# A change to a kernel

A Trainium2 kernel in raw Bass. Each change is traced through the code before it is run; then its result is given, and at the end why.

## The inputs

From the reference program:

~~~python
kernel_name = 'mk_adaln_d1_jaxref_r4_51b11c'
_drawn_inputs = setup_inputs
def setup_inputs(seed: int=0):
    np.random.seed(seed)
    _w = jnp.asarray
    def _L0_attn_setup():
        import jax, jax.numpy as jnp
        import numpy as np
        EMBED_DIM = 256
        NUM_HEADS = 16
        HEAD_DIM = EMBED_DIM // NUM_HEADS
        key = jax.random.key(seed)
        k1, k2, k3, k4 = jax.random.split(key, 4)
        B, S, D = (2, 512, EMBED_DIM)
        x = jax.random.normal(k1, (B, S, D), dtype=jnp.float32)
        xpos = jax.random.randint(k2, (B, S), 0, 512, dtype=jnp.int32)
        qkv_w = jax.random.normal(k3, (3 * D, D), dtype=jnp.float32) * D ** (-0.5)
        proj_w = jax.random.normal(k4, (D, D), dtype=jnp.float32) * D ** (-0.5)
        proj_b = jnp.zeros((D,), dtype=jnp.float32)
        return {'x': x, 'xpos': xpos, 'qkv_w': qkv_w, 'proj_w': proj_w, 'proj_b': proj_b}
    _L0_attn_in = _L0_attn_setup()
    def _L0_ffn_setup():
        import jax, jax.numpy as jnp
        import numpy as np
        B, T, D, H, R, N = (16, 256, 256, 64, 64, 8)
        key = jax.random.key(seed)
        ks = jax.random.split(key, 8)
        s = lambda k, shape, fan: jax.random.normal(k, shape, jnp.float32) / np.sqrt(fan)
        return {'x': jax.random.normal(ks[0], (B, T, D), jnp.float32), 'W_base': s(ks[1], (D, D), D), 'b_base': jnp.zeros((D,), jnp.float32), 'W_enc': s(ks[2], (N, D, H), D), 'b_enc': jnp.zeros((N, H), jnp.float32), 'W_dec': s(ks[3], (N, H, D), H), 'b_dec': jnp.zeros((N, D), jnp.float32), 'W_down': s(ks[4], (N, D, R), D), 'b_down': jnp.zeros((N, R), jnp.float32), 'W_up': s(ks[5], (N, R, D), R), 'b_up': jnp.zeros((N, D), jnp.float32), 'connected_idx': jnp.arange(N, dtype=jnp.int32)}
    _L0_ffn_in = _L0_ffn_setup()
    _L0_c = _w((lambda *s: np.random.randn(*s).astype(np.float32) * 0.05)(4, 256))
    _L0_wmod = _w((lambda *s: np.random.randn(*s).astype(np.float32) * 0.05)(256, 6 * 256) * 256 ** (-0.5))
    _d = {'L0_attn_x': _L0_attn_in['x'], 'L0_attn_xpos': _L0_attn_in['xpos'], 'L0_attn_qkv_w': _L0_attn_in['qkv_w'], 'L0_attn_proj_w': _L0_attn_in['proj_w'], 'L0_attn_proj_b': _L0_attn_in['proj_b'], 'L0_ffn_W_base': _L0_ffn_in['W_base'], 'L0_ffn_b_base': _L0_ffn_in['b_base'], 'L0_ffn_W_enc': _L0_ffn_in['W_enc'], 'L0_ffn_b_enc': _L0_ffn_in['b_enc'], 'L0_ffn_W_dec': _L0_ffn_in['W_dec'], 'L0_ffn_b_dec': _L0_ffn_in['b_dec'], 'L0_ffn_W_down': _L0_ffn_in['W_down'], 'L0_ffn_b_down': _L0_ffn_in['b_down'], 'L0_ffn_W_up': _L0_ffn_in['W_up'], 'L0_ffn_b_up': _L0_ffn_in['b_up'], 'L0_ffn_connected_idx': _L0_ffn_in['connected_idx'], 'L0_c': _L0_c, 'L0_wmod': _L0_wmod}
    _x0 = _d['L0_attn_x']
    _d['L0_attn_x'] = jax.random.normal(jax.random.fold_in(jax.random.key(seed), 1), (4, 1024, 256), dtype=_x0.dtype)
    del _x0
    return _d
def setup_inputs(seed=0):
    import zlib
    import numpy as np
    out = dict(_drawn_inputs(seed))
    spreads = {'L0_attn_proj_b': (0.0, 0.565),
     'L0_ffn_b_base': (0.0, 0.316),
     'L0_ffn_b_enc': (0.0, 0.1),
     'L0_ffn_b_dec': (0.0, 0.1),
     'L0_ffn_b_down': (0.0, 0.472),
     'L0_ffn_b_up': (0.0, 0.343)}
    factors = {'L0_attn_qkv_w': 2.818, 'L0_attn_proj_w': 2.766}
    for name, (base, spread) in spreads.items():
        noise = np.random.default_rng([zlib.crc32(name.encode()), seed]).standard_normal(out[name].shape)
        drawn = base * np.exp(spread * noise) if base else spread * noise
        out[name] = jnp.asarray(drawn.astype(out[name].dtype))
    for name, factor in factors.items():
        out[name] = (out[name] * factor).astype(out[name].dtype)
    return out
~~~

## The kernel

This version passes the check below. Parts that the changes do not touch are left out, as marked.

~~~python
from contextlib import ExitStack
import concourse.bass as bass
from concourse import mybir
F = mybir.dt.float32
R = mybir.dt.float32r
I32 = mybir.dt.int32
U32 = mybir.dt.uint32
ACT = mybir.ActivationFunctionType
ALU = mybir.AluOpType
AX = mybir.AxisListType
NB, T, D = 4, 1024, 256
NH, HD = 16, 16
NE, H = 8, 64
# ... lines 14 to 29 stand in the diff
    def emit(self, eng):
        seen = {}
        for after, fn, sem in self.ops:
            for s, n in after:
# ... lines 34 to 37 left out
            if sem is not None:
                ins.then_inc(sem, 1)
class Landing:
    def __init__(self, sem):
        self.sem, self.n = sem, 0
    def ev(self):
        return (self.sem, self.n)
def adaln_block(nc, x, wqkvT, wpT, pb, wbase, bbase, wenc, benc, bencc, wdec, wdecT, bdecT,
                wdown, bdown, wup, bup, cidx, cT, wmod, consts, out):
    ctx = ExitStack()
    with ctx:
        def sb(name, shape, dt=F):
            return ctx.enter_context(nc.sbuf_tensor(name, shape, dt))
        def sem(name):
            return ctx.enter_context(nc.semaphore(name))
        pM = ctx.enter_context(nc.psum_tensor("pM", [128, 2, 512], F))
        pE = ctx.enter_context(nc.psum_tensor("pE", [128, NEB, 512], F))
        pO = ctx.enter_context(nc.psum_tensor("pO", [128, 512], F))
        pX = ctx.enter_context(nc.psum_tensor("pX", [128, 5 - NEB, 512], F))
        modd = nc.dram_tensor("modd", [NB, 6 * D], F, kind="Internal").ap()
        QO = sb("QO", [128, 2, 4, T], R)
        KO = sb("KO", [128, 2, 4, T], R)
        V = sb("V", [128, 2, 8, NH, HD + 1])
        P = sb("P", [128, 2, 4, 512])
        hi = sb("hi", [128, T], R)
        lo = sb("lo", [128, T], R)
        osb = sb("osb", [128, 512])
        Atok = sb("Atok", [128, 8, D])
        xin = sb("xin", [128, 2, D])
        h1T = sb("h1T", [128, 2, T])
        h2T = sb("h2T", [128, 2, T])
        x2 = sb("x2", [128, 8, D])
        X = sb("X", [128, 8, D + 2])
# ... lines 71 to 76 left out
        wbg = sb("wbg", [128, 2, D])
# ... lines 78 to 84 left out
        bc = sb("bc", [128, 4, D])
        pbb = sb("pbb", [128, D])
        nbe = sb("nbe", [128, 512])
        cst = sb("cst", [128, 138])
        cT_s = sb("cT_s", [128, 2, NB])
# ... lines 90 to 98 stand in the diff
        nh = sb("nh", [128, 8])
        mx = sb("mx", [128, 2, 16, 2])
        mxc = sb("mxc", [128, 16])
        mhl = sb("mhl", [128, 2, 32])
        mh = sb("mh", [128, 16], R)
# ... lines 104 to 117 left out
        be = sb("be", [128, 4, 8])
        bec = sb("bec", [128, 4])
# ... lines 120 to 126 left out
        ident = cst[:, 0:128]
        bmask = cst[:, 128:130]
        iota8 = cst[0:1, 130:138]
        wmod_s = Hb[:, 0:6, :].rearrange("p a b -> p (a b)").rearrange("p (c n) -> p c n", c=2)
        wdT_s = Hb[:, 6:8, :]
        AT = Hb[:, 0:4, :].rearrange("p a b -> p (a b)").rearrange("p (c n) -> p c n", c=2)
        gt = Atok[0:NB, 0:4, :].rearrange("p (a b) n -> p a b n", a=2)
        modr = X[0:NB, :, :].rearrange("p a b -> p (a b)")
# ... lines 135 to 146 stand in the diff
                self.t, self.ev, self.held, self.at = t, None, False, 0
            def free(self, ev):
                self.ev, self.held = ev, False
        banks = [Bank(pX[:, i, :]) for i in range(5 - NEB)]
        spare = [Bank(pM[:, i, :]) for i in range(2)] + [Bank(pE[:, i, :]) for i in range(NEB)]
        turn = [0]
        use = {"banks": banks + spare}
        def grab():
            bk = min((x for x in use["banks"] if not x.held), key=lambda x: x.at)
            turn[0] += 1
# ... lines 157 to 171 stand in the diff
                dma("w0", wd[:, :, 0:D], wdec.rearrange("(c p) n -> p c n", p=128)),
                dma("w1", wdT_s, wdecT.rearrange("(c p) n -> p c n", p=128)),
                dma("w2", bec[:, :], bencc),
                dma("w3", bdT[:, :, :], bdecT.rearrange("(c p) n -> p c n", p=128)),
# ... lines 176 to 185 left out
        ev_nh = pool.do(lambda e: e.memset(nh[:, :], -0.5))
# ... lines 187 to 189 left out
        ev_pone = pool.do(lambda e: e.memset(pf, 1.0), ev_vone)
        for half in (0, 1):
            for slot in (0, 1):
                ev_kone = dma("kone", KO[64 * half + QC:64 * half + QM, slot, :, :].bitcast(F), pf, ev_pone)
        ev_po = dve.do(lambda e: e.memset(pO[:, :], 0.0))
        c8 = cT_s[:, :, :].rearrange("p a b -> p (a b)")
        e1 = act.do(lambda e: e.activation(sg[:, 0, :], c8, ACT.Exp, scale=-1.0), ev_cT)
# ... lines 197 to 282 stand in the diff
            for _ in range(n):
                while moving:
                    try:
                        next(moving[0])
                        break
                    except StopIteration:
                        moving.pop(0)
        e_done = {}
        def qk_group(b, o, w, half):
            def f():
                bk = grab()
                r0 = 256 * w + 128 * o
                for c in range(2):
                    a = mm(bk.t[:, :], wqkv_s[:, c, r0:r0 + 128], h1T[:, c, 512 * half:512 * half + 512],
                           ev_wqkv, *after(bk.ev), h1_ready[b][2 * half + 1], start=c == 0, stop=c == 1,
                           inc=c == 1)
                    if c == 0:
                        yield
# ... lines 301 to 329 stand in the diff
        def v_group(b, k):
            def f():
                bk = grab()
                for t in range(2):
                    for c in range(2):
                        tt = 2 * k + t
# ... lines 336 to 347 left out
        m_last = {}
        m_rows = {}
        mx_free = [None, None]
        def operand(buf, gi, j, rows, sl):
            base = 64 * (j % 2)
            return buf[base:base + rows, (gi // 2) % 2, 2 * (gi % 2) + j // 2, sl]
        def m_tile(i):
            hq, k = divmod(i, 32)
            gi, c = divmod(hq, 2)
            k, kh = divmod(k, 2)
# ... lines 358 to 376 stand in the diff
            bk = grab()
            gi, c = divmod(hq, 2)
# ... lines 379 to 393 stand in the diff
            gi, u = divmod(U, 16)
            c, kb = divmod(u, 8)
            s = e_count[0] % NEB
# ... lines 397 to 403 stand in the diff
            last["E"][s] = g
            exp_ev[U] = g
        def pv(U):
            gi, u = divmod(U, 16)
# ... lines 408 to 420 left out
        at_ev = {}
        def o_turn(U):
            bk = grab()
            gi, u = divmod(U, 16)
            c, b, g = u // 8, gi // 4, gi % 4
            for k in range(4):
                a = tr(bk.t[:, 128 * k:128 * k + 128], osb[:, 128 * k:128 * k + 128], ident,
                       last["osb_in"], *after(bk.ev), inc=k == 3)
            last["osb"] = a
            v = bk.t[:, :].rearrange("p (k j e) -> p k j e", k=4, j=4)
            a = dve.do(lambda e: e.reciprocal(rec[:, :, :], v[:, :, :, HD]), a)
# ... lines 432 to 441 stand in the diff
                c, th = k // 2, k % 2
                for t in range(4):
                    a = tr(bk.t[:, 128 * t:128 * t + 128], Atok[:, 4 * th + t, 128 * c:128 * c + 128], ident,
                           last["Atok"], *after(bk.ev), inc=t == 3)
                at_ev[(b, k)] = a
                a = act.do(lambda e: e.activation(AT[:, c, 512 * th:512 * th + 512], bk.t[:, :], ACT.Copy),
                           *after(a, st.get("Hread"), st.get("setup")))
                bk.free(a)
                st["AT"] = a
            return f
        def prep(b):
# ... lines 453 to 460 stand in the diff
                            *after(st["bc"], st["w"][4], st.get("proj")))
                a = pool.do(lambda e: e.tensor_tensor(bc[:, 0, :], pbb[:, :], bc[:, 0, :], ALU.mult), a,
                            st["w"][7])
                pool.do(lambda e: e.tensor_tensor(wbg[:, :, :], wb_s[:, :, :], gb, ALU.mult), st["w"][5],
                        *after(st.get("outmm")))
                for t in range(8):
                    st["x2"] = pool.do(lambda e, t=t: e.tensor_tensor(x2[:, t, :], x2[:, t, :], bc[:, 0, :],
                                                                      ALU.add), ev, a)
            return f
        def proj(b, k):
            def f():
                bk = grab()
                for t in range(2):
                    for c in range(2):
                        tt = 2 * k + t
                        a = mm(bk.t[:, 256 * t:256 * t + 256], AT[:, c, 128 * tt:128 * tt + 128], wpg[:, c, :],
                               st["AT"], st["x2"], *after(bk.ev), start=c == 0, stop=c == 1,
                               inc=c == 1 and t == 1)
                    if t == 0:
                        yield
                st["proj"] = a
                sl = x2[:, 2 * k:2 * k + 2, :]
                a = dve.do(lambda e: e.tensor_tensor(sl, bk.t[:, :].rearrange("p (t n) -> p t n", t=2), sl,
                                                     ALU.add), a)
# ... lines 485 to 501 stand in the diff
                evs = []
                for t in (2 * k, 2 * k + 1):
                    if t % 2:
# ... lines 505 to 511 stand in the diff
                        out=X[:, t, 0:D], in0=X[:, t, 0:D], scalar=rs2[:, 1, t:t + 1], in1=bc[:, 1, :],
                        op0=ALU.mult, op1=ALU.add), evs[i])
                st[("X", k)] = a
                for t in (2 * k, 2 * k + 1):
# ... lines 516 to 521 left out
        def x_turn(b, k):
            def f():
                bk = grab()
                c, th = k % 2, k // 2
                for t in range(4):
                    a = tr(bk.t[:, 128 * t:128 * t + 128], X[:, 4 * th + t, 128 * c:128 * c + 128], ident,
# ... lines 528 to 534 stand in the diff
        def enc(b, t):
            def f():
                bk = grab()
                for c in range(2):
                    a = mm(bk.t[:, :], h2T[:, c, 128 * t:128 * t + 128], wenc_s[:, c, :], st[("h2T", t // 4)],
                           st["w"][6], *after(bk.ev), start=c == 0, stop=c == 1, inc=c == 1)
                    if c == 0:
                        yield
                a = dve.do(lambda e: e.tensor_tensor(Hb[:, t, :], bk.t[:, :], nbe[:, :], ALU.max),
                           *after(a, st["nbe"], st["proj"], st.get("Hread")))
                bk.free(a)
                st["H"] = a
            return f
        def gram_c(b, p):
            def f():
                bk = grab()
                for t in range(8):
                    a = mm(bk.t[:, 0:D + 2], Hb[:, t, 128 * p:128 * p + 128], X[:, t, :], st["H"], *after(bk.ev),
                           st["xone"], start=t == 0, stop=t == 7, inc=t == 7)
                    if t in (1, 3, 5):
                        yield
                st["Xread"] = a
                a = dve.do(lambda e: e.tensor_tensor_reduce(junk[:, :], bk.t[:, 0:D + 2], wd[:, p, :], 1.0, 0.0,
                                                            ALU.mult, ALU.add, accC[:, p:p + 1]),
                           *after(a, st["wd"], st.get("junk"), st.get("acc_read")))
                bk.free(a)
                st["junk"] = a
            return f
        def gram_a(b, p):
            def f():
                bk = grab()
                for t in range(8):
                    a = mm(bk.t[:, 0:128], Hb[:, t, 128 * p:128 * p + 128], Hb[:, t, 128 * p:128 * p + 128],
                           st["H"], *after(bk.ev), start=t == 0, stop=t == 7, inc=t == 7)
                    if t == 3:
                        yield
                st["Hread"] = a
                a = dve.do(lambda e: e.tensor_tensor_reduce(junk[:, 0:128], bk.t[:, 0:128], ww[:, p, :], 1.0, 0.0,
                                                            ALU.mult, ALU.add, accA[:, p:p + 1]),
                           *after(a, st["ww"], st.get("junk"), st.get("acc_read")))
                bk.free(a)
                st["junk"] = a
# ... lines 577 to 618 left out
        def fetch(b):
            def f():
                vals = {}
                def dyn(place, dst, src, *evs):
                    if place not in places:
                        places[place] = Landing(sem("d_" + place))
                    p = places[place]
                    p.n += 16
                    sp.do(lambda e: e.dma_start(dst, src(vals["v"])).then_inc(p.sem, 16), *evs, inc=False)
# ... lines 628 to 645 left out
        def mid_mm(b, half):
            def f():
                bk = grab()
                for c in range(2):
                    a = mm(bk.t[0:H, :], wdn[:, c, :], h2T[:, c, 512 * half:512 * half + 512], st["sel"],
                           *after(bk.ev), start=c == 0, stop=c == 1, inc=c == 1)
                    if c == 0:
                        yield
                st["midmm"] = a
                a = act.do(lambda e: e.activation(mid[0:H, :], bk.t[0:H, :], ACT.Relu, bias=bdn[:, 0:1]),
                           *after(a, st.get("outmm")))
                bk.free(a)
# ... lines 658 to 672 stand in the diff
                    if t == 0:
                        yield
                st["outmm"] = a
                sl = x2[:, 2 * k:2 * k + 2, :]
                a = dve.do(lambda e: e.tensor_tensor(sl, bk.t[:, :].rearrange("p (t n) -> p t n", t=2), sl,
                                                     ALU.add), a)
                bk.free(a)
                st["x2_out"] = dma("out", out.rearrange("b (t p) d -> b p t d", p=128)[b, :, 2 * k:2 * k + 2, :],
                                   sl, a)
# ... lines 682 to 690 stand in the diff
                    a = mm(bk.t[:, 8 * c:8 * c + 8], wd[:, p, 128 * c:128 * c + 128], be[:, p, :], g,
                           st["w"][0], *after(bk.ev), start=p == 0, stop=p == 3, inc=p == 3)
            a = dve.do(lambda e: e.tensor_tensor(bT[:, :, :], bk.t[:, 0:16].rearrange("p (c n) -> p c n", c=2),
# ... lines 694 to 701 left out
        def setup_b():
# ... lines 703 to 738 left out
        def at(U, *fs):
            plan.setdefault(U, []).extend(fs)
        def ln1_at(b, k, U):
            at(U, ln1_load(b, k))
            at(U + 2, ln1_stats(b, k))
            at(U + 3, ln1_norm(b, k))
            at(U + 5, ln1_turn(b, k))
# ... lines 746 to 763 stand in the diff
                    at(B + u, enc(q, t))
                for p, (u, v) in enumerate(((27, 30), (31, 35), (36, 39), (40, 45))):
                    at(B + u, gram_c(q, p))
# ... lines 767 to 782 stand in the diff
                at(B + 33, qk_group(b + 1, 0, 0, 0))
                at(B + 34, qk_group(b + 1, 0, 0, 1))
                at(B + 42, qk_group(b + 1, 0, 1, 0))
                at(B + 43, qk_group(b + 1, 0, 1, 1))
# ... lines 787 to 803 stand in the diff
        def m_some(n):
            nonlocal m_next
            for _ in range(n):
# ... lines 807 to 820 stand in the diff
                while going:
                    try:
                        next(going[0])
                        break
                    except StopIteration:
                        going.pop(0)
        def pieces(fs):
            for f in fs:
                g = f()
# ... lines 830 to 847 stand in the diff
                    step()
            if U:
                pv(U - 1)
        pv(NU - 1)
        for bk, ev in zip(spare, last["M"] + last["E"]):
            bk.ev = ev
        use["banks"] = banks + spare
        o_turn(NU - 1)
        for U in sorted(k for k in plan if k >= NU):
# ... lines 857 to 863 stand in the diff
            sp.emit(e)
        @block.tensor
        def _(e):
            pe.emit(e)
        @block.vector
        def _(e):
            dve.emit(e)
        @block.scalar
        def _(e):
            act.emit(e)
        @block.gpsimd
        def _(e):
# ... lines 876 to 907 left out
~~~

## The check

Each version is built for the chip and then run in the instruction-level simulator with its race detector on. The run must end, and the outputs must be finite and agree with the reference within bounds. A version can fail by a data race, a semaphore race, a deadlock, NaN or inf, wrong values, a read of memory that it has not written, or a refusal by the build. The simulator fills memory that was never written with NaN and refuses most reads of bytes that still belong to an earlier tile.

## Change 1, to the kernel above

~~~diff
--- before.py
+++ after.py
@@ -14,16 +14,16 @@
 QC = 48
 QM = QC + 2
 NEB = 3
-LA = 4
-MD = 1
-MV = 1
-MJ = 2
+LA = 5
+LB = 10
+SLACK, SLIP = 0.9, 0.3
 UB = 64
 EPS = 1e-5
 class Queue:
     def __init__(self, sem):
-        self.sem, self.n, self.ops = sem, 0, []
-    def do(self, fn, *after, inc=True):
+        self.sem, self.n, self.ops, self.work = sem, 0, [], 0.0
+    def do(self, fn, *after, inc=True, cost=0.25):
+        self.work += cost
         self.n += inc
         self.ops.append((after, fn, self.sem if inc else None))
         return (self.sem, self.n)
@@ -90,9 +90,9 @@
         sg = sb("sg", [128, 3, 2 * NB])
         modT = sb("modT", [128, 4, NB])
         ones = sb("ones", [128, 8])
-        st1 = sb("st1", [128, 2, 6])
-        mv1 = sb("mv1", [128, 2, 2])
-        rs1 = sb("rs1", [128, 2, 2])
+        st1 = sb("st1", [128, 4, 2, 6])
+        mv1 = sb("mv1", [128, 4, 2, 2])
+        rs1 = sb("rs1", [128, 4, 2, 2])
         st2 = sb("st2", [128, 8, 6])
         mv2 = sb("mv2", [128, 8, 2])
         rs2 = sb("rs2", [128, 2, 8])
@@ -135,12 +135,12 @@
         pe, act, dve, pool = (Queue(sem(n)) for n in ("s_pe", "s_act", "s_dve", "s_pool"))
         sp = Queue(None)
         places = {}
-        def dma(place, dst, src, *after):
+        def dma(place, dst, src, *after, q=None):
             if place not in places:
                 places[place] = Landing(sem("d_" + place))
             p = places[place]
             p.n += 16
-            sp.do(lambda e: e.dma_start(dst, src).then_inc(p.sem, 16), *after, inc=False)
+            (q or sp).do(lambda e: e.dma_start(dst, src).then_inc(p.sem, 16), *after, inc=False)
             return p.ev()
         class Bank:
             def __init__(self, t):
@@ -157,15 +157,75 @@
             bk.held, bk.at = True, turn[0]
             return bk
         def mm(outp, lhsT, rhs, *after, start=True, stop=True, inc=True, skip=False):
+            cost = rhs.shape[-1] / 2400 * (1 if rhs.dtype == R else 4 if outp.shape[0] > 32 else 1)
             return pe.do(lambda e: e.matmul(outp, lhsT, rhs, start=start, stop=stop,
-                                            skip_group_check=skip), *after, inc=inc)
+                                            skip_group_check=skip), *after, inc=inc, cost=cost)
         def tr(outp, in_, idn, *after, inc=True):
-            return pe.do(lambda e: e.transpose(outp, in_, idn), *after, inc=inc)
+            return pe.do(lambda e: e.transpose(outp, in_, idn), *after, inc=inc, cost=0.11)
+        x_tiles = x.rearrange("b (t p) d -> b p t d", p=128)
+        def after(*evs):
+            return [e for e in evs if e is not None]
+        st, last = {}, {}
+        h1_ready = [[None] * 4 for _ in range(NB)]
+        h1_read = [None]
+        xin_free = [None]
+        def tokens(b, k):
+            return xin[:, :, :] if b else x2[:, 2 * k:2 * k + 2, :]
+        def ln1_load(b, k):
+            def f():
+                last["xin", k] = dma(f"xin{b and 4 or k}", tokens(b, k), x_tiles[b, :, 2 * k:2 * k + 2, :],
+                                     *after(xin_free[0] if b else None))
+            return f
+        def ln1_stats(b, k):
+            def f():
+                x = tokens(b, k)
+                for t in range(2):
+                    a = dve.do(lambda e, t=t: e.bn_stats(st1[:, k, t, :], x[:, t, :]), last["xin", k])
+                    if t == 0:
+                        yield
+                for t in range(2):
+                    a = dve.do(lambda e, t=t: e.bn_aggr(mv1[:, k, t, :], st1[:, k, t, :]), a)
+                a = pool.do(lambda e: e.tensor_scalar(rs1[:, k, 0, :], mv1[:, k, :, 1], EPS, None, ALU.add), a,
+                            ev_nh)
+                last["rs1", k] = pool.do(lambda e: e.tensor_tensor(rs1[:, k, 1, :], rs1[:, k, 0, :], nh[:, 0:2],
+                                                                   ALU.pow), a)
+            return f
+        def ln1_norm(b, k):
+            def f():
+                x = tokens(b, k)
+                q = pool if b else dve
+                for t in range(2):
+                    last["xn", k] = q.do(lambda e, t=t: e.tensor_scalar(
+                        x[:, t, :], x[:, t, :], mv1[:, k, t, 0:1], rs1[:, k, 1, t:t + 1], ALU.subtract,
+                        ALU.mult), last["rs1", k])
+            return f
+        def ln1_turn(b, k):
+            def f():
+                x = tokens(b, k)
+                bk = grab()
+                for c in range(2):
+                    for t in range(2):
+                        a = tr(bk.t[:, 256 * c + 128 * t:256 * c + 128 * t + 128],
+                               x[:, t, 128 * c:128 * c + 128], ident, last["xn", k], ev_cst, *after(bk.ev),
+                               inc=c == 1 and t == 1)
+                if b:
+                    xin_free[0] = a
+                else:
+                    st["x2_read"] = a
+                for c in range(2):
+                    g = act.do(lambda e, c=c: e.activation(
+                        h1T[:, c, 256 * k:256 * k + 256], bk.t[:, 256 * c:256 * c + 256], ACT.Identity,
+                        bias=modT[:, c, b:b + 1], scale=modT[:, 2 + c, b:b + 1]),
+                        *after(a, ev_modT, h1_read[0]))
+                bk.free(g)
+                h1_ready[b][k] = g
+            return f
         ev_cst = dma("cst", cst[:, :], consts)
         ev_cT = dma("cT", cT_s[:, :, :], cT.rearrange("(c p) b -> p c b", p=128))
-        x_tiles = x.rearrange("b (t p) d -> b p t d", p=128)
-        ev_xin = dma("xin", xin[:, :, :], x_tiles[0, :, 0:2, :])
-        ev_wmod = dma("wmod", wmod_s, wmod.rearrange("(c p) n -> p c n", p=128))
+        wmod_c = wmod.rearrange("(c p) n -> p c n", p=128)
+        ev_wmod = [dma("wmod0", wmod_s[:, :, 0:512], wmod_c[:, :, 0:512])]
+        for k in range(4):
+            ln1_load(0, k)()
         ev_wqkv = dma("wqkv", wqkv_s[:, :, :], wqkvT.rearrange("(c p) n -> p c n", p=128))
         def load_ffn_weights():
             evs = [
@@ -197,86 +257,46 @@
         e2 = dve.do(lambda e: e.tensor_scalar(sg[:, 1, :], sg[:, 0, :], 1.0, None, ALU.add), e1)
         e3 = dve.do(lambda e: e.reciprocal(sg[:, 2, :], sg[:, 1, :]), e2)
         e4 = dve.do(lambda e: e.tensor_tensor(sg[:, 0, :], sg[:, 2, :], c8, ALU.mult), e3)
-        mod_ev = []
-        for j in range(3):
+        mod_ev = {}
+        def mod_mm(j):
             bk = grab()
             for c in range(2):
                 ev = mm(bk.t[0:NB, :], sg[:, 0, NB * c:NB * c + NB],
-                        wmod_s[:, c, 512 * j:512 * j + 512], e4, ev_wmod, start=c == 0, stop=c == 1,
-                        inc=c == 1)
-            mod_ev.append(act.do(lambda e, j=j, bk=bk: e.activation(modr[:, 512 * j:512 * j + 512],
-                                                                    bk.t[0:NB, :], ACT.Copy), ev))
-            bk.free(mod_ev[-1])
+                        wmod_s[:, c, 512 * j:512 * j + 512], e4, ev_wmod[min(j, 1)], *after(bk.ev),
+                        start=c == 0, stop=c == 1, inc=c == 1)
+            mod_ev[j] = act.do(lambda e: e.activation(modr[:, 512 * j:512 * j + 512], bk.t[0:NB, :],
+                                                      ACT.Copy), ev)
+            bk.free(mod_ev[j])
+        mod_mm(0)
         evc = dve.do(lambda e: e.tensor_scalar(modr[:, 256:512], modr[:, 256:512], 1.0, None, ALU.add), mod_ev[0])
-        evb = dve.do(lambda e: e.tensor_scalar(modr[:, 1024:1280], modr[:, 1024:1280], 1.0, None, ALU.add),
-                     mod_ev[2])
-        evg = []
-        for k, o in ((0, 512), (1, 1280)):
-            a = dve.do(lambda e, k=k, o=o: e.tensor_scalar(gt[:, k, 0, :], modr[:, o:o + 256], 0.0, 2.0,
-                                                           ALU.is_ge, ALU.mult), mod_ev[2])
-            a = dve.do(lambda e, k=k, o=o: e.scalar_tensor_tensor(
-                out=gt[:, k, 1, :], in0=modr[:, o:o + 256], scalar=-1.0, in1=modr[:, o:o + 256],
-                op0=ALU.mult, op1=ALU.max))
-            a = dve.do(lambda e, k=k: e.tensor_scalar(gt[:, k, 1, :], gt[:, k, 1, :], 0.25, None, ALU.max), a)
-            evg.append(dve.do(lambda e, k=k, o=o: e.scalar_tensor_tensor(
-                out=modr[:, o:o + 256], in0=gt[:, k, 0, :], scalar=-1.0, in1=gt[:, k, 1, :],
-                op0=ALU.add, op1=ALU.mult), a))
-        ev_modd = dma("modd", modd, modr[:, 0:6 * D], evc, evb, *evg)
         bk0 = grab()
         for k in range(4):
             evt = tr(bk0.t[:, NB * k:NB * k + NB], modr[:, 128 * k:128 * k + 128], ident[0:NB, 0:NB],
                      evc, ev_cst, inc=k == 3)
         ev_modT = dve.do(lambda e: e.tensor_copy(modT[:, :, :].rearrange("p a b -> p (a b)"), bk0.t[:, 0:16]), evt)
         bk0.free(ev_modT)
-        last = {"P": [ev_kone] * 2, "M": None, "pO": ev_po,
-                "hilo_in": None, "xin": ev_xin}
-        def after(*evs):
-            return [e for e in evs if e is not None]
-        h1_ready = [[None] * 4 for _ in range(NB)]
-        h1_read = [None]
-        xin_free = [None]
-        def ln1_load(b, k):
-            def f():
-                if (b, k) != (0, 0):
-                    last["xin"] = dma("xin", xin[:, :, :], x_tiles[b, :, 2 * k:2 * k + 2, :],
-                                      *after(xin_free[0]))
-            return f
-        def ln1_stats(b, k):
-            def f():
-                for t in range(2):
-                    a = dve.do(lambda e, t=t: e.bn_stats(st1[:, t, :], xin[:, t, :]), last["xin"])
-                    if t == 0:
-                        yield
-                for t in range(2):
-                    a = dve.do(lambda e, t=t: e.bn_aggr(mv1[:, t, :], st1[:, t, :]), a)
-                a = pool.do(lambda e: e.tensor_scalar(rs1[:, 0, :], mv1[:, :, 1], EPS, None, ALU.add), a, ev_pone)
-                a = pool.do(lambda e: e.tensor_tensor(rs1[:, 1, :], rs1[:, 0, :], nh[:, 0:2], ALU.pow), a)
-                last["rs1"] = a
-            return f
-        def ln1_norm(b, k):
-            def f():
-                for t in range(2):
-                    last["xn"] = pool.do(lambda e, t=t: e.tensor_scalar(
-                        xin[:, t, :], xin[:, t, :], mv1[:, t, 0:1], rs1[:, 1, t:t + 1], ALU.subtract,
-                        ALU.mult), last["rs1"])
-            return f
-        def ln1_turn(b, k):
-            def f():
-                bk = grab()
-                for c in range(2):
-                    for t in range(2):
-                        a = tr(bk.t[:, 256 * c + 128 * t:256 * c + 128 * t + 128],
-                               xin[:, t, 128 * c:128 * c + 128], ident, last["xn"], *after(bk.ev),
-                               inc=c == 1 and t == 1)
-                xin_free[0] = a
-                for c in range(2):
-                    g = act.do(lambda e, c=c: e.activation(
-                        h1T[:, c, 256 * k:256 * k + 256], bk.t[:, 256 * c:256 * c + 256], ACT.Identity,
-                        bias=modT[:, c, b:b + 1], scale=modT[:, 2 + c, b:b + 1]),
-                        *after(a, ev_modT, h1_read[0]))
-                bk.free(g)
-                h1_ready[b][k] = g
-            return f
+        def mod_rest():
+            mod_mm(1)
+            yield
+            mod_mm(2)
+            yield
+            evb = dve.do(lambda e: e.tensor_scalar(modr[:, 1024:1280], modr[:, 1024:1280], 1.0, None, ALU.add),
+                         mod_ev[2])
+            evg = []
+            for k, o in ((0, 512), (1, 1280)):
+                a = dve.do(lambda e, k=k, o=o: e.tensor_scalar(gt[:, k, 0, :], modr[:, o:o + 256], 0.0, 2.0,
+                                                               ALU.is_ge, ALU.mult), mod_ev[1], mod_ev[2])
+                a = dve.do(lambda e, k=k, o=o: e.scalar_tensor_tensor(
+                    out=gt[:, k, 1, :], in0=modr[:, o:o + 256], scalar=-1.0, in1=modr[:, o:o + 256],
+                    op0=ALU.mult, op1=ALU.max))
+                a = dve.do(lambda e, k=k: e.tensor_scalar(gt[:, k, 1, :], gt[:, k, 1, :], 0.25, None, ALU.max), a)
+                evg.append(dve.do(lambda e, k=k, o=o: e.scalar_tensor_tensor(
+                    out=modr[:, o:o + 256], in0=gt[:, k, 0, :], scalar=-1.0, in1=gt[:, k, 1, :],
+                    op0=ALU.add, op1=ALU.mult), a))
+            st["gt"] = evg[-1]
+            st["modd"] = dma("modd", modd, modr[:, 0:6 * D], evc, evb, *evg)
+        last.update({"P": [ev_kone] * 2, "M": None, "pO": ev_po,
+                "hilo_in": [None, None]})
         oct_ready = {}
         moving = []
         def move(n):
@@ -301,29 +321,36 @@
                 h1_read[0] = a
                 cs = slice(512 * half, 512 * half + 512)
                 sc = 0.25 if w == 0 else 1.0
-                a = act.do(lambda e: e.activation(hi[:, cs], bk.t[:, :], ACT.Copy, scale=sc),
-                           *after(a, last["hilo_in"]))
-                a = dve.do(lambda e: e.scalar_tensor_tensor(out=lo[:, cs], in0=bk.t[:, :], scalar=sc,
-                                                            in1=hi[:, cs].bitcast(F), op0=ALU.mult,
+                hi_, lo_ = hi, lo
+                if (b, o, w) == (0, 0, 1):
+                    hi_, lo_ = h2T[:, 0, :].bitcast(R), h2T[:, 1, :].bitcast(R)
+                else:
+                    assert half or not moving
+                a = act.do(lambda e: e.activation(hi_[:, cs], bk.t[:, :], ACT.Copy, scale=sc),
+                           *after(a, *last["hilo_in"]))
+                a = dve.do(lambda e: e.scalar_tensor_tensor(out=lo_[:, cs], in0=bk.t[:, :], scalar=sc,
+                                                            in1=hi_[:, cs].bitcast(F), op0=ALU.mult,
                                                             op1=ALU.subtract), a)
                 bk.free(a)
                 if half == 1:
                     slot = (2 * b + o) % 2
                     dst = KO if w else QO
-                    parts = (hi, lo, hi) if w else (hi, hi, lo)
+                    parts = (hi_, lo_, hi_) if w else (hi_, hi_, lo_)
                     n = 2 * b + o
                     evs = after(a, ev_kone, e_done.get(n - 2))
-                    def copies():
-                        for h in range(8):
+                    def copies(g):
+                        for h in range(4 * g, 4 * g + 4):
                             for r in range(3):
                                 p0 = 64 * (h % 2) + 16 * r
-                                ev = dma(f"op{w}{slot}", dst[p0:p0 + 16, slot, h // 2, :].bitcast(F),
-                                         parts[r][16 * h:16 * h + 16, :].bitcast(F), *evs)
-                                if h == 7 and r == 2:
-                                    last["hilo_in"] = ev
-                                    oct_ready[(n, w)] = ev
+                                first = n == 0 and w
+                                ev = dma(f"op{w}{slot}{g}" + "p" * first, dst[p0:p0 + 16, slot, h // 2, :].bitcast(F),
+                                         parts[r][16 * h:16 * h + 16, :].bitcast(F), *evs,
+                                         q=pool if first else sp)
                                 yield
-                    moving.append(copies())
+                        oct_ready[(2 * n + g, w)] = ev
+                        if hi_ is hi:
+                            last["hilo_in"][g] = ev
+                    moving.extend((copies(0), copies(1)))
             return f
         v_ready = {}
         pv_done = {}
@@ -358,19 +385,18 @@
             j, qb = divmod(k, 4)
             s = i % 2
             q0 = 512 * c + 128 * qb
-            n = gi // 2
             a = mm(pM[:, s, :], operand(QO, gi, j, QC, slice(q0, q0 + 128)),
                    operand(KO, gi, j, QC, slice(512 * kh, 512 * kh + 512)), *after(last["M"][s]),
-                   oct_ready[(n, 0)], oct_ready[(n, 1)])
+                   oct_ready[(gi, 0)], oct_ready[(gi, 1)])
             g = dve.do(lambda e: e.tensor_reduce(mx[:, hq % 2, k:k + 1, kh], pM[:, s, :], AX.X, ALU.max,
-                                                 negate=True), *after(a, mx_free[hq % 2]))
+                                                 negate=True), *after(a, mx_free[hq % 2]), cost=0.62)
             last["M"][s] = g
             if i % 32 == 31:
                 v = mx[:, hq % 2, :, :]
                 a = dve.do(lambda e: e.tensor_tensor(mxc[:, :], v[:, :, 0], v[:, :, 1], ALU.min), g)
-                a = dve.do(lambda e: e.tensor_copy(mh[:, :], mxc[:, :]), a)
-                dve.do(lambda e: e.tensor_copy(mhl[:, hq % 2, 0:16], mh[:, :].bitcast(F)), a)
-                m_last[hq] = dve.do(lambda e: e.tensor_tensor(mhl[:, hq % 2, 16:32], mxc[:, :],
+                a = pool.do(lambda e: e.tensor_copy(mh[:, :], mxc[:, :]), a)
+                pool.do(lambda e: e.tensor_copy(mhl[:, hq % 2, 0:16], mh[:, :].bitcast(F)), a)
+                m_last[hq] = pool.do(lambda e: e.tensor_tensor(mhl[:, hq % 2, 16:32], mxc[:, :],
                                                               mh[:, :].bitcast(F), ALU.subtract), a)
                 mx_free[hq % 2] = m_last[hq]
         def m_turn(hq):
@@ -379,15 +405,14 @@
             a = tr(bk.t[0:32, 0:128], mhl[:, hq % 2, :], ident, m_last[hq], *after(bk.ev))
             mx_free[hq % 2] = a
             a = act.do(lambda e: e.activation(mT[:, hq % 2, :], bk.t[0:32, 0:128], ACT.Copy),
-                       *after(a, m_rows.get(hq - 2)))
+                       *after(a, *(m_rows.get((hq - 2, j)) for j in range(4))))
             bk.free(a)
-            for r in range(2):
-                for j in range(4):
+            for j in range(4):
+                for r in range(2):
                     p0 = 64 * (j % 2) + QC + r
                     dst = QO[p0:p0 + 1, (gi // 2) % 2, 2 * (gi % 2) + j // 2, 512 * c:512 * c + 512]
-                    ev = dma(f"m{hq % 2}", dst.rearrange("p (a b) -> p a b", a=4).bitcast(F),
+                    m_rows[(hq, j)] = dma(f"m{hq % 2}{j}", dst.rearrange("p (a b) -> p a b", a=4).bitcast(F),
                              mT[16 * r + 4 * j:16 * r + 4 * j + 4, hq % 2, :], a)
-            m_rows[hq] = ev
         e_count = [0]
         exp_ev = {}
         def e_tile(U, j):
@@ -397,7 +422,7 @@
             e_count[0] += 1
             a = mm(pE[:, s, :], operand(KO, gi, j, QM, slice(128 * kb, 128 * kb + 128)),
                    operand(QO, gi, j, QM, slice(512 * c, 512 * c + 512)),
-                   *after(m_rows[2 * gi + c], last["E"][s], oct_ready[(gi // 2, 0)], oct_ready[(gi // 2, 1)]))
+                   *after(m_rows[(2 * gi + c, j)], last["E"][s], oct_ready[(gi, 0)], oct_ready[(gi, 1)]))
             e_done[gi // 2] = a
             g = act.do(lambda e: e.activation(P[:, U % 2, j, :], pE[:, s, :], ACT.Exp),
                        *after(a, last["P"][U % 2]))
@@ -432,10 +457,9 @@
             dst = Atok[:, 4 * c:4 * c + 4, 64 * g:64 * g + 64].rearrange("p k (j e) -> p k j e", j=4)
             a = dve.do(lambda e: e.tensor_tensor(
                 dst, v[:, :, :, 0:HD], rec[:, :, :].unsqueeze(3).to_broadcast([128, 4, 4, HD]), ALU.mult),
-                *after(a, at_ev.get((b - 1, 3))))
+                *after(a, at_ev.get((b - 1, 3)), st["gt"]))
             bk.free(a)
             last["Atok"] = a
-        st = {}
         def at_turn(b, k):
             def f():
                 bk = grab()
@@ -453,8 +477,8 @@
             def f():
                 for k, o in enumerate((512, 768, 1024, 1280)):
                     st["bc"] = dma("bc", bc[:, k, :], modd[b:b + 1, o:o + 256].to_broadcast([128, 256]),
-                                   *after(ev_modd, st.get("bc_read")))
-                ev = dma("x2", x2[:, :, :], x_tiles[b], *after(st.get("x2_out")))
+                                   *after(st["modd"], st.get("bc_read")))
+                ev = dma("x2", x2[:, :, :], x_tiles[b], *after(st.get("x2_out"), st["x2_read"]))
                 ga = bc[:, 0:1, :].to_broadcast([128, 2, D])
                 gb = bc[:, 3:4, :].to_broadcast([128, 2, D])
                 a = pool.do(lambda e: e.tensor_tensor(wpg[:, :, :], wp_s[:, :, :], ga, ALU.mult),
@@ -485,17 +509,19 @@
                 bk.free(a)
                 for t in range(2):
                     yield
-                    st["st2"] = dve.do(lambda e, t=t: e.bn_stats(st2[:, 2 * k + t, :], x2[:, 2 * k + t, :]), a)
-            return f
-        def ln2_stats(b):
-            def f():
-                a = st["st2"]
-                for t in range(8):
-                    a2 = dve.do(lambda e, t=t: e.bn_aggr(mv2[:, t, :], st2[:, t, :]), a)
-                a = pool.do(lambda e: e.tensor_scalar(rs2[:, 0, :], mv2[:, :, 1], EPS, None, ALU.add), a2)
-                st["rs2"] = pool.do(lambda e: e.tensor_tensor(rs2[:, 1, :], rs2[:, 0, :], nh[:, :], ALU.pow), a)
-                if b == 0:
-                    st["xone"] = pool.do(lambda e: e.memset(X[:, :, D:D + 2], 1.0), ev_modd, evt)
+                    st[("st2", k)] = dve.do(lambda e, t=t: e.bn_stats(st2[:, 2 * k + t, :], x2[:, 2 * k + t, :]), a)
+            return f
+        def ln2_stats(b, k):
+            def f():
+                if (b, k) == (0, 0):
+                    st["xone"] = pool.do(lambda e: e.memset(X[:, :, D:D + 2], 1.0), st["modd"], evt)
+                t0 = 2 * k
+                for t in (t0, t0 + 1):
+                    a = dve.do(lambda e, t=t: e.bn_aggr(mv2[:, t, :], st2[:, t, :]), st[("st2", k)])
+                a = pool.do(lambda e: e.tensor_scalar(rs2[:, 0, t0:t0 + 2], mv2[:, t0:t0 + 2, 1], EPS, None,
+                                                      ALU.add), a)
+                st[("rs2", k)] = pool.do(lambda e: e.tensor_tensor(rs2[:, 1, t0:t0 + 2], rs2[:, 0, t0:t0 + 2],
+                                                                   nh[:, 0:2], ALU.pow), a)
             return f
         def ln2_norm(b, k):
             def f():
@@ -505,7 +531,7 @@
                         yield
                     evs.append(dve.do(lambda e, t=t: e.scalar_tensor_tensor(
                         out=X[:, t, 0:D], in0=x2[:, t, :], scalar=mv2[:, t, 0:1], in1=bc[:, 2, :],
-                        op0=ALU.subtract, op1=ALU.mult), *after(st["rs2"], st["bc"], st.get("Xread"), ev_modd, evt)))
+                        op0=ALU.subtract, op1=ALU.mult), *after(st[("rs2", k)], st["bc"], st.get("Xread"), st["modd"], evt)))
                 for i, t in enumerate((2 * k, 2 * k + 1)):
                     yield
                     a = dve.do(lambda e, t=t: e.scalar_tensor_tensor(
@@ -528,7 +554,7 @@
                            st[("X", 2 * th + t // 2)], *after(bk.ev), inc=t == 3)
                 a = act.do(lambda e: e.activation(h2T[:, c, 512 * th:512 * th + 512], bk.t[:, :], ACT.Identity,
                                                   accum_out=xbar[:, c, th:th + 1]),
-                           *after(a, st.get("outmm"), st.get("Lmm")))
+                           *after(a, st.get("outmm"), st.get("Lmm"), oct_ready[(0, 1)], oct_ready[(1, 1)]))
                 bk.free(a)
                 st[("h2T", th)] = a
             return f
@@ -658,15 +684,23 @@
                 st["mid"] = a
                 st["relu"] = a
             return f
+        def out_base(k, t, bk):
+            tt = 2 * k + t
+            for c in range(2):
+                mm(bk.t[:, 256 * t:256 * t + 256], h2T[:, c, 128 * tt:128 * tt + 128], wbg[:, c, :],
+                   *after(bk.ev), st["x2"], start=c == 0, stop=False, inc=False)
+            return bk
+        def base_first():
+            for k in range(4):
+                st[("base", k)] = out_base(k, 0, grab())
         def out_mm(b, k):
             def f():
-                bk = grab()
+                bk = st.pop(("base", k), None) or out_base(k, 0, grab())
                 for t in range(2):
                     tt = 2 * k + t
                     o = bk.t[:, 256 * t:256 * t + 256]
-                    for c in range(2):
-                        mm(o, h2T[:, c, 128 * tt:128 * tt + 128], wbg[:, c, :], *after(bk.ev), st["x2"],
-                           start=c == 0, stop=False, inc=False)
+                    if t:
+                        out_base(k, 1, bk)
                     m0 = 128 * (tt % 4)
                     a = mm(o, mid[0:H + 1, m0:m0 + 128], wug[:, :], st["mid"], st["wug"], ev_mid1,
                            start=False, inc=t == 1)
@@ -682,9 +716,9 @@
             return f
         def setup_a():
             bk = grab()
-            a = dve.do(lambda e: e.memset(be[:, :, :], 0.0))
+            a = pool.do(lambda e: e.memset(be[:, :, :], 0.0))
             for p in range(4):
-                g = dve.do(lambda e, p=p: e.tensor_scalar(be[:, p, 2 * p:2 * p + 2], bmask, bec[:, p:p + 1],
+                g = pool.do(lambda e, p=p: e.tensor_scalar(be[:, p, 2 * p:2 * p + 2], bmask, bec[:, p:p + 1],
                                                           None, ALU.mult), a, st["w"][2], ev_cst)
             for c in range(2):
                 for p in range(4):
@@ -746,18 +780,27 @@
         for b in range(NB + 1):
             B = UB * b
             if b < NB:
-                at(B + 0, qk_group(b, 1, 0, 0))
-                at(B + 1, qk_group(b, 1, 0, 1))
-                at(B + 8, qk_group(b, 1, 1, 0))
-                at(B + 9, qk_group(b, 1, 1, 1))
+                d = 0
+                if b == 0:
+                    at(2, mod_rest)
+                    at(5, setup_a)
+                    at(7, setup_b)
+                    at(10, setup_c)
+                at(B + d, qk_group(b, 1, 0, 0))
+                at(B + d + 1, qk_group(b, 1, 0, 1))
+                at(B + d + 8, qk_group(b, 1, 1, 0))
+                at(B + d + 9, qk_group(b, 1, 1, 1))
             if b >= 1:
                 q = b - 1
-                at(B + 2, at_turn(q, 0), at_turn(q, 1), at_turn(q, 2), at_turn(q, 3))
+                at(B + 2, at_turn(q, 2), at_turn(q, 3))
                 for k, u in enumerate((3, 5, 6, 7)):
                     at(B + u, proj(q, k))
-                at(B + 10, ln2_stats(q))
+                    if q == NB - 1 and k:
+                        at(B + u, ln2_stats(q, k - 1), ln2_norm(q, k - 1))
                 for k in range(4):
-                    at(B + 11 + k + k // 2, ln2_norm(q, k))
+                    if q < NB - 1 or k == 3:
+                        at(B + 10 + k + k // 2, ln2_stats(q, k))
+                        at(B + 11 + k + k // 2, ln2_norm(q, k))
                 for k, u in enumerate((14, 14, 18, 18)):
                     at(B + u, x_turn(q, k))
                 for t, u in enumerate((17, 18, 19, 20, 21, 22, 23, 25)):
@@ -767,16 +810,16 @@
                     at(B + v, gram_a(q, p))
                 at(B + 47, select(q))
                 at(B + 48, fetch(q))
+                if q == NB - 1:
+                    at(B + 49, base_first)
                 for h in range(2):
                     at(B + 53 + 4 * h, mid_mm(q, h))
                     at(B + 54 + 4 * h, out_mm(q, 2 * h))
                     at(B + 55 + 4 * h, out_mm(q, 2 * h + 1))
             if b < NB:
+                at(B + 55, at_turn(b, 0))
+                at(B + 56, at_turn(b, 1))
                 at(B + 60, prep(b))
-            if b == 0:
-                at(2, setup_a)
-                at(4, setup_b)
-                at(6, setup_c)
             if b + 1 < NB:
                 for k in range(4):
                     ln1_at(b + 1, k, B + 10 + 5 * k)
@@ -787,17 +830,18 @@
                 for k, u in enumerate((49, 50, 51, 56)):
                     at(B + u, v_group(b + 1, k))
         for k in range(4):
-            for f in (ln1_load, ln1_stats, ln1_norm, ln1_turn):
-                for _ in f(0, k)() or ():
-                    pass
+            for _ in ln1_stats(0, k)():
+                pass
+        for k in range(4):
+            ln1_norm(0, k)()
+            ln1_turn(0, k)()
         for w in range(2):
             for half in range(2):
                 for _ in qk_group(0, 0, w, half)():
                     pass
-            move(99)
-        for k in range(4):
-            for _ in v_group(0, k)():
-                pass
+        moving[1], moving[2] = moving[2], moving[1]
+        move(48)
+        ev_wmod.append(dma("wmod1", wmod_s[:, :, 512:], wmod_c[:, :, 512:]))
         st["w"] = load_ffn_weights()
         n_m = 32 * 8 * NB
         m_next = 0
@@ -807,14 +851,6 @@
                 if m_next < n_m:
                     m_tile(m_next)
                     m_next += 1
-        last["M"] = [bk.ev for bk in spare[0:2]]
-        use["banks"] = banks + spare[2:]
-        m_some(32)
-        m_turn(0)
-        m_some(4 * LA)
-        NU = UB * NB
-        last["E"] = [bk.ev for bk in spare[2:]]
-        use["banks"] = banks
         going = []
         def step(n=1):
             for _ in range(n):
@@ -830,18 +866,33 @@
                 if g is not None:
                     yield from g
                     yield
+        last["M"] = [bk.ev for bk in spare[0:2]]
+        use["banks"] = banks + spare[2:]
+        going.append(pieces([v_group(0, 0), v_group(0, 1), v_group(0, 2), v_group(0, 3)]))
+        step(99)
+        m_some(32)
+        m_turn(0)
+        step(99)
+        NU = UB * NB
+        last["E"] = [bk.ev for bk in spare[2:]]
+        use["banks"] = banks
+        turned = 1
         for U in range(NU):
+            m_ready = m_next // 32
             going.append(pieces(plan.get(U, ())))
-            if (U + LA) % 8 == MD - 1 and U + LA >= 8:
-                turn_at = (U + LA) // 8
-            else:
-                turn_at = None
             for j in range(4):
                 e_tile(U, j)
-                m_some(1)
-                move(MV)
-                if j == MJ and turn_at is not None and turn_at < 2 * 4 * NB:
-                    m_turn(turn_at)
+                n = 4 * U + j + 1
+                lead = m_next - 32 - n
+                dve.work = max(dve.work, pe.work - SLACK)
+                pe.work = max(pe.work, dve.work - SLACK)
+                m_some(min(n // 2, 4 * LA) - lead)
+                if m_next - 32 - n < 4 * LB and dve.work < pe.work + SLIP:
+                    m_some(1)
+                move(1)
+                if j == 2 and turned < m_ready:
+                    m_turn(turned)
+                    turned += 1
                 if j == 1 and U % 8 == 1 and U > 1:
                     o_turn(U - 2)
                 else:
@@ -857,7 +908,7 @@
             going.append(pieces(plan[U]))
         while going:
             step()
-        sp.do(lambda e: None, st["x2_out"], ev_modd, inc=False)
+        sp.do(lambda e: None, st["x2_out"], st["modd"], inc=False)
         block = ctx.enter_context(nc.Block())
         @block.sync
         def _(e):
~~~

### Trace

1. Inventory, in diff order.
- Constants and `Queue`: LA becomes 5, and LB, SLACK and SLIP arrive; `work` is bookkeeping for the M-tile pacing.
- `st1`, `mv1`, `rs1` gain a k axis.
- `dma` gains `q`.
- ln1 functions move up; batch 0 stages tokens in `x2` with semaphores `xin0..3`, later batches use `xin` with `xin4`.
- `wmod` loads in two parts; `mod_rest` is deferred.
- qk (0,0,1) stages in `h2T`; the copies split into two groups per octet, the first K copies on the pool queue.
- The `mh`/`mhl` chain moves to pool; `m_rows` becomes per j.
- `ln2_stats` becomes per k; `base_first`/`out_base` are new; the `be` ops move to pool.
- The plan and the M-tile pacing change.

2. Batch 0 in `x2`. `ln1_load(0,k)` lands in `x2[:, 2k:2k+2]`, each with its own semaphore at 16. `bn_stats` waits for it, pool makes `rs1`, and the DVE norm waits `last["rs1", k]`. `prep(0)` overwrites `x2` with `st.get("x2_out"), st["x2_read"]`; the latter is the last transpose, and PE matmul-class work completes in program order. Staging reads all precede it.

3. Does `ln1_stats(1,0)`, whose load waits for nothing, overwrite `mv1[:,0]` too soon? Batch 0's pool reads are covered, because the DVE norm already waited for `rs1`, and DVE is FIFO. Pool rewrites `rs1` only after the new `bn_aggr`, later than that norm. For b=2, `xin_free` comes from turn (1,3), which follows the pool norms. Ordered.

4. Modulation. `mod_mm(0)` reads columns 0:512 after `wmod0`. At U=2 `mod_mm(1)` takes `ev_wmod[1]`, appended before the main loop. `gt` lies in `Atok`; the first `o_turn` is at U=9 and waits `st["gt"]`, set in mod_rest's third step. `X` writes wait `st["modd"]`, after the last read of `modr`. `bk0` has no `bk.ev` wait, but it is only the second bank grabbed, so its `ev` is None.

5. `h2T` as hi/lo. For (0,0,1) ACT and DVE write it and pool DMAs read it, 12 per group on `op100p` and `op101p`, full count 192 each. `x_turn` waits `oct_ready[(0,1)], oct_ready[(1,1)]`, exactly those two. Lines left out could name `h2T` in setup; no printed line does. The separate "p" names keep the pool and SP increments apart.

6. When is `oct_ready` set? A generator sets it on its 13th `next`. The start makes 48 moves over four generators in the order w0g0, w1g0, w0g1, w1g1, so `(1,1)` is still unset; `(0,0)` and `(0,1)` are set. Then U=0, j=0 calls `move(1)`, which sets it and empties `moving` before the first `step`. Hence `assert half or not moving` holds for qk (0,1,0,0).

7. The other asserts. For b≥1, half 1 at B+1 finishes at j=2 (`o_turn` takes j=1). The 25 moves run from B+1 j3 to B+7 j3, and half 0 of w=1 is at B+8. For the next octet, half 1 finishes at B+34 j1; 25 moves end at B+40, and half 0 is at B+42. Both clear.

8. Can M tiles outrun `oct_ready` and raise a KeyError? With a lead of 40, tile 256(b+1) would be reached at B+46 j0, whereas w1g0, issued at B+43 j1, sets its key at B+46 j2. That would fail. Is a lead of 40 reachable?

9. Each trip n rises by 1, so the lead falls by 1. `m_some(min(n // 2, 4 * LA) - lead)` only fills to 20, then at most one tile is added. The lead therefore tops out at 21: at or above the floor, one tile per trip only holds it. Tile 256(b+1) needs 52+n ≥ 256b+256, so n=256b+204, at B+50 j3. The key exists from B+46; step 8's case does not arise. For gi=4b+2 the need is B+18 and the key comes at B+12 j3.

10. Lower side: are the `m_rows` keys present for E tiles? For hq=1, E starts at U=8. By n=24 the fill gives m_next ≥ 32+24+12=68, so `m_ready` is 2 at U=6 and the turn comes at U=6 j2. Later, m_next ≥ 52+n finishes hq about five U before its use. Present.

11. `mxc` is now read by pool and rewritten by DVE for hq+1, with only `g` in the wait list. Does anything order them? `m_turn(hq)` puts a transpose waiting `m_last[hq]` on PE; it is emitted within two U of hq's end, well before the 32nd tile of hq+1. That tile's matmul follows the transpose on PE, its reduce waits for the matmul, and the `mxc` write waits for the reduce. Transitively ordered. `mh` closes the same way; for `mhl`, the hq-2 transpose is in `mx_free`, awaited by the reduces. If pool rounds `mh` differently, the pair still carries the maximum, and a shift common to a row cancels in softmax.

12. `m{hq%2}{j}`: two DMAs add 32. `m_turn(hq)` has ACT wait all four `m_rows` of hq-2 before issuing new ones, so a wait for 32 is not met by later increments. The QO rows being overwritten belonged to gi-4, whose E reads finished before the operand copies through `e_done`.

13. `at_turn(b,0)` and `(b,1)` at B+55 and B+56 read channels 0:128, written by heads groups 0 and 1, last by `o_turn` at B+33. They write `AT` over `Hb`; the previous batch's last gram is at B+45 and `Hread` is awaited. Wmod reads are earlier PE work.

14. `base_first` holds 4 of 7 banks after NU, leaving 3; the generators run one at a time. `out_base(k,0)` starts with `start=c == 0`, and the later mid matmul adds with `start=False` in the same bank. `out_base(k,1)`'s start clears bits across the bank, which the Trainium skill's PSUM page says leaves data alone; the t=0 sum is complete by then.

15. `ln2_stats` per k: in the tail, `ln2_norm(3,3)` is at B+15 and x_turn's th=1 at B+18. `xone` is set at `(0,0)`. Pool's `be` ops use SBUF operands only. Every wait names an event emitted earlier, so no cycle forms.

16. No printed line yields a failure. The riskiest new access is the DVE rewrite of `mxc` against pool's reads, closed by `m_last[hq]` in `m_turn` on PE; next is the operand lead, closed by the fill arithmetic. Forecast: the version should pass, with residual doubt over left-out setup lines and pool writing a float32r tile.

Verdict before the run: it passes the check (chance of passing: 77 in 100).

### Result

The version passed the check.

## Why change 1 passed

A near version failed with a data race:

~~~text
RaceCondition: Single-core race (core 0)
WRITE(hi) without proper synchronization with prior op READ(hi) that updates d_op001 to 32, but this WRITE only waited on d_op001 >= 0. The prior op is SDMA packets on HWDGE queue of SP (qSPDynamicHW) engines 0,1,2,3,4,5,6,7,8,9,10,11,12,13,14,15 (#25 on engine 0).
Prior Instruction I-80 :  SP DMACopy out=[dt.float32@QO_set+133120:[[8192, 16], [1, 1024]]] in=[dt.float32@hi_set+65536:[[1024, 16], [1, 1024]]] queue=qSPDynamicHW mode=Copy oob_is_err=True cce_op=AluOpType.bypass single_packet=False ant_dge_precooked=False  update:S[d_op001]+=16
[cut]
~~~

From that version to this one (the hunks that bear on the fault; 2 others are left out):

~~~diff
--- before.py
+++ after.py
@@ -298,5 +297,5 @@
             st["modd"] = dma("modd", modd, modr[:, 0:6 * D], evc, evb, *evg)
         last.update({"P": [ev_kone] * 2, "M": None, "pO": ev_po,
-                "hilo_in": None})
+                "hilo_in": [None, None]})
         oct_ready = {}
         moving = []
@@ -323,5 +322,5 @@
                 cs = slice(512 * half, 512 * half + 512)
                 sc = 0.25 if w == 0 else 1.0
-                hi_, lo_ = hi[:, :], lo[:, :]
+                hi_, lo_ = hi, lo
                 if (b, o, w) == (0, 0, 1):
                     hi_, lo_ = h2T[:, 0, :].bitcast(R), h2T[:, 1, :].bitcast(R)
@@ -329,5 +328,5 @@
                     assert half or not moving
                 a = act.do(lambda e: e.activation(hi_[:, cs], bk.t[:, :], ACT.Copy, scale=sc),
-                           *after(a, last["hilo_in"]))
+                           *after(a, *last["hilo_in"]))
                 a = dve.do(lambda e: e.scalar_tensor_tensor(out=lo_[:, cs], in0=bk.t[:, :], scalar=sc,
                                                             in1=hi_[:, cs].bitcast(F), op0=ALU.mult,
@@ -344,11 +343,12 @@
                             for r in range(3):
                                 p0 = 64 * (h % 2) + 16 * r
-                                ev = dma(f"op{w}{slot}{g}", dst[p0:p0 + 16, slot, h // 2, :].bitcast(F),
+                                first = n == 0 and w
+                                ev = dma(f"op{w}{slot}{g}" + "p" * first, dst[p0:p0 + 16, slot, h // 2, :].bitcast(F),
                                          parts[r][16 * h:16 * h + 16, :].bitcast(F), *evs,
-                                         q=pool if n == 0 and w else sp)
+                                         q=pool if first else sp)
                                 yield
                         oct_ready[(2 * n + g, w)] = ev
-                        if g == 1:
-                            last["hilo_in"] = ev
+                        if hi_ is hi:
+                            last["hilo_in"][g] = ev
                     moving.extend((copies(0), copies(1)))
             return f
~~~

The easiest place to break is reuse of `hi` and `lo` by `qk_group(0, 1, 0, 0)`. Its ACT and DVE writes must follow all 24 Q copies of octet 0. The K copies of that octet read `h2T` instead.

With the swap the finishing order is w0g0, w1g0, w0g1, w1g1; without it w1g1 would be last too. The near version stored one event under `if g == 1:`. So w1g1, which finishes at U=0 j=0, replaced the event of `op001` with that of a copy that reads `h2T`. The next write of `hi` then had no wait on `op001`. The message shows this: prior `READ(hi)`, `hi_set+65536` (head 4, row 64), updating `d_op001` to 32, with the write waiting only for 0. The writer is not named; it is likely this ACT copy. M tiles do not help: by then they have waited for group 0 only.

Here `if hi_ is hi:` skips the `h2T` copies, `last["hilo_in"][g]` keeps both groups, and `*last["hilo_in"]` waits for 192 on `op000` and on `op001`. The plain `hi_, lo_ = hi, lo` makes the identity test true. The deciding rule, that reuse waits for every DMA reading the buffer, comes from the message; the DMA page likewise leaves ordering to the full completion semaphore.

On a chip. No chip run of this version is shown, and a pass in the simulator leaves that open.

The trace in hindsight. Steps 8 and 9 decided the lead (at most 21; tile 256(b+1) at B+50 j3, key at B+46 j2), and these recount correctly. The gap is `last["hilo_in"]`: step 6 has the finishing order and step 7 tests the assert, but no step asks which copies the write of `hi` waits for, so the riskiest access was missed. Step 5 rested partly on left-out setup lines, and step 11's remark on rounding was a guess. The pass settles, for the build and simulator only, the pool write of a float32r tile and the left-out setup lines.

To carry over. When a change gives some copies a different staging buffer, check that the event guarding reuse of the old buffer still comes from the copies that read it, one for each separate semaphore.
